# A change to a kernel

A Trainium2 kernel in raw Bass. Each change is traced through the code before it is run; then its result is given, and at the end why.

## The inputs

From the reference program:

~~~python
kernel_name = 'mk_recurrent_d4_jaxref_r8_28fdd6'
~~~

The reference program's inputs, by name, type and shape:

~~~text
L0_attn_x: float32 [4, 512, 128]
L0_attn_W_in: float32 [384, 128]
L0_attn_conv_w: float32 [192, 4]
L0_attn_conv_b: float32 [192]
L0_attn_W_gates: float32 [384, 192]
L0_attn_b_gates: float32 [384]
L0_attn_forget_base: float32 [192]
L0_attn_W_out: float32 [128, 192]
L0_ffn_weight: float32 [128, 128]
L0_ffn_disha: float32 [64, 128]
L1_attn_ln1_w: float32 [2, 128]
L1_attn_ln2_w: float32 [2, 128]
L1_attn_x_maa: float32 [2, 128]
L1_attn_w_maa: float32 [2, 128]
L1_attn_k_maa: float32 [2, 128]
L1_attn_v_maa: float32 [2, 128]
L1_attn_r_maa: float32 [2, 128]
L1_attn_g_maa: float32 [2, 128]
L1_attn_tm_w1: float32 [2, 128, 160]
L1_attn_tm_w2: float32 [2, 5, 32, 128]
L1_attn_td_w1: float32 [2, 128, 64]
L1_attn_td_w2: float32 [2, 64, 128]
L1_attn_time_decay: float32 [2, 2, 64]
L1_attn_time_first: float32 [2, 2, 64]
L1_attn_Wr: float32 [2, 128, 128]
L1_attn_Wk: float32 [2, 128, 128]
L1_attn_Wv: float32 [2, 128, 128]
L1_attn_Wo: float32 [2, 128, 128]
L1_attn_Wg: float32 [2, 128, 128]
L1_attn_gn_w: float32 [2, 128]
L1_attn_gn_b: float32 [2, 128]
L1_attn_ck_maa: float32 [2, 128]
L1_attn_cr_maa: float32 [2, 128]
L1_attn_cWk: float32 [2, 128, 384]
L1_attn_cWv: float32 [2, 384, 128]
L1_attn_cWr: float32 [2, 128, 128]
L1_attn_ln_out_w: float32 [128]
L1_ffn_Wqkv: float32 [6, 128, 3072]
L1_ffn_q_scale: float32 [6, 64]
L1_ffn_k_scale: float32 [6, 64]
L1_ffn_Wo: float32 [6, 1024, 128]
L1_ffn_ln_g: float32 [6, 128]
L1_ffn_ln_b: float32 [6, 128]
L1_ffn_W1: float32 [6, 128, 682]
L1_ffn_b1: float32 [6, 682]
L1_ffn_W2: float32 [6, 341, 128]
L1_ffn_b2: float32 [6, 128]
L2_attn_Wq: float32 [128, 128]
L2_attn_bq: float32 [128]
L2_attn_Wk: float32 [128, 128]
L2_attn_bk: float32 [128]
L2_attn_Wv: float32 [128, 128]
L2_attn_bv: float32 [128]
L2_attn_Wo: float32 [128, 128]
L2_attn_bo: float32 [128]
L2_ffn_gate_weight: float32 [16, 128]
L2_ffn_e_bias: float32 [16]
L2_ffn_gate_proj: float32 [16, 64, 128]
L2_ffn_up_proj: float32 [16, 64, 128]
L2_ffn_down_proj: float32 [16, 128, 64]
L3_attn_Wkqv: float32 [4, 128, 384]
L3_attn_Wm1: float32 [4, 128, 256]
L3_attn_bm1: float32 [4, 256]
L3_attn_Wm2: float32 [4, 128, 128]
L3_attn_bm2: float32 [4, 128]
L3_attn_gn_g: float32 [4, 128]
L3_attn_gn_b: float32 [4, 128]
L3_attn_Wf1: float32 [4, 128, 256]
L3_attn_bf1: float32 [4, 256]
L3_attn_Wf2: float32 [4, 256, 128]
L3_attn_bf2: float32 [4, 128]
L3_attn_ln_g: float32 [4, 128]
L3_attn_ln_b: float32 [4, 128]
L3_ffn_router_prob: float32 [4, 256, 4]
L3_ffn_norm_w: float32 [128]
L3_ffn_norm_b: float32 [128]
L3_ffn_q_w: float32 [128, 128]
L3_ffn_q_b: float32 [128]
L3_ffn_k_w: float32 [128, 128]
L3_ffn_k_b: float32 [128]
L3_ffn_v_w: float32 [128, 128]
L3_ffn_v_b: float32 [128]
L3_ffn_o_w: float32 [128, 128]
L3_ffn_o_b: float32 [128]
~~~

## The kernel

This version passes the check below. Parts that the changes do not touch are left out, as marked.

~~~python
from contextlib import ExitStack, contextmanager
import numpy as np
import concourse.bass as bass
from concourse import mybir
F32 = mybir.dt.float32
ALU = mybir.AluOpType
ACT = mybir.ActivationFunctionType
AX = mybir.AxisListType
P = 128
BATCH = 4
SEQ = 512
TOK = BATCH * SEQ
NSLAB = 20
LN_EPS = 1e-5
def offsets(parts):
    at, where = 0, {}
    for name, width in parts:
# ... lines 18 to 24 stand in the diff
            ("w_out0", P), ("w_out1", P), ("ffn", P), ("disha", P),
            ("conv_w", 8), ("conv_b", 2), ("b_forget", 2), ("b_inp", 2), ("forget_base", 2)]
RAISED = 1
@contextmanager
def phase(nc, names, raised=False):
# ... lines 30 to 40 left out
class Chain:
    def __init__(self, engine, sem, base=0, passed=None):
        self.engine, self.sem, self.base, self.n, self.passed = engine, sem, base, 0, passed
    def __call__(self, ins):
        ins.then_inc(self.sem, 1)
# ... lines 46 to 51 left out
def cols(b):
    return slice(b * SEQ, (b + 1) * SEQ)
RSQRT_SEED = 0x5F3759DF
def inverse_root(step, v, value, shifted, grown, root, done):
# ... lines 56 to 60 left out
        step(v.scalar_tensor_tensor(out=grown, in0=grown, scalar=-0.5, in1=root, op0=ALU.mult, op1=ALU.mult))
# ... lines 62 to 65 left out
def layer_norm(nc, m, src, dst, gamma=None, beta=None, tag="ln", groups=1):
    ps, cen, sq = m.psum, m.slab(NSLAB - 1), m.slab(NSLAB - 2)
    mean = m.mean if groups == 1 else m.mean_halves
    average = mean[:, 0:P:P // groups]
    n = 4 * groups
    stats = [m.slab(NSLAB - 3)[:, 8 * n * h:8 * n * h + 8 * n] for h in range(2)]
    with phase(nc, f"{tag}_mean {tag}_centred {tag}_squared {tag}_var {tag}_own {tag}_root {tag}_spread {tag}_normed") as (
            block, mean_ready, centred, squared, var_ready, own, root_ready, spread_ready, normed):
        def variance(h):
            return ps[:, 4 + 2 * h:6 + 2 * h, 0:n]
        def part(h, i):
            return stats[h][:, 2 * n * i:2 * n * i + 2 * n]
# ... lines 78 to 107 left out
            def roots(h):
                dve.wait_ge(var_ready, 2 * h + 2)
                value, shifted, grown, root = (part(h, i) for i in range(4))
                step(nc.vector.tensor_scalar(value.rearrange("p (b t) -> p b t", b=2), variance(h), LN_EPS, None, ALU.add))
                inverse_root(step, nc.vector, value, shifted, grown, root, root_ready)
# ... lines 113 to 128 left out
def spread_norm(nc, m, src, dst, gamma=None, beta=None, tag="ln", mean=None, refine=True):
    ps, cen, sq, step = m.psum, m.slab(NSLAB - 1), m.slab(NSLAB - 2), m.slab(NSLAB - 3)
    mean = m.mean if mean is None else mean
    with phase(nc, f"{tag}_mean {tag}_centred {tag}_squared {tag}_var {tag}_std {tag}_own {tag}_normed") as (
            block, mean_ready, centred, squared, var_ready, std_ready, own, normed):
        @block.tensor
        def _(pe):
            for b in range(BATCH):
                nc.tensor.matmul(ps[:, b, :], mean, src[:, cols(b)], start=True, stop=True).then_inc(mean_ready, 1)
            for b in range(BATCH):
                pe.wait_ge(squared, b + 1)
                nc.tensor.matmul(ps[:, 4 + b, :], mean, sq[:, cols(b)], start=True, stop=True).then_inc(var_ready, 1)
# ... lines 141 to 153 left out
        def _(dve):
# ... lines 155 to 158 left out
            for b in range(BATCH):
# ... lines 160 to 172 left out
                else:
                    nc.vector.scalar_tensor_tensor(out=out[:, cols(b)], in0=cen[:, cols(b)], scalar=gamma,
                                                   in1=sq[:, cols(b)], op0=ALU.mult, op1=ALU.mult).then_inc(normed, 1)
def add_product(nc, x, s, g, tag="residual"):
    with phase(nc, f"{tag}_gated") as (block, gated):
        @block.gpsimd
        def _(pool):
            for b in range(BATCH):
                nc.gpsimd.tensor_tensor(s[:, cols(b)], s[:, cols(b)], g[:, cols(b)], ALU.mult).then_inc(gated, 1)
        @block.vector
        def _(dve):
            for b in range(BATCH):
                dve.wait_ge(gated, b + 1)
                nc.vector.tensor_tensor(x[:, cols(b)], x[:, cols(b)], s[:, cols(b)], ALU.add)
class Memory:
    def __init__(self, nc, ctx):
        self.nc = nc
        self.slabs = ctx.enter_context(nc.sbuf_tensor("slabs", [P, NSLAB * TOK], F32))
        where, width = offsets(CONST_PARTS)
        self.const = ctx.enter_context(nc.sbuf_tensor("constants", [P, width], F32))
        self.psum = ctx.enter_context(nc.psum_tensor("psum", [P, 8, 512], F32))
        self.masks = ctx.enter_context(nc.sbuf_tensor("window_masks", [P, 320], F32))[:, :]
        self.weights = ctx.enter_context(nc.sbuf_tensor("weights", [P, 5632], F32))
        def constant(name, rows=P):
# ... lines 197 to 203 stand in the diff
def load(nc, pairs, tag):
    with phase(nc, f"{tag}_loaded") as (block, loaded):
        @block.sync
        def _(sp):
            for dst, src in pairs:
                sp.dma_start(dst, src).then_inc(loaded, 16)
            sp.wait_ge(loaded, 16 * len(pairs))
def block0(nc, m, ins, x):
    where, width = offsets(L0_PARTS)
    W = m.weights
    load(nc, [(W[:, 0:width], ins["L0"])], "l0")
    def w(name, a=0, n=None, rows=P):
        o, width = where[name]
        return W[0:rows, o + a:o + (a + n if n else width)]
    xn = m.slab(1)
    layer_norm(nc, m, x, xn, tag="l0ln")
    ps = m.psum
# ... lines 221 to 228 left out
    units = [(c, b) for c in range(2) for b in range(BATCH)]
# ... lines 230 to 267 left out
        def _(act):
            for n, (c, b) in enumerate(units):
                act.wait_ge(gate_product, n + 1)
                nc.scalar.activation(gate[0:HC, c, cols(b)], ps[0:HC, n, :], ACT.Gelu).then_inc(gate_done, 1)
            for b in range(BATCH):
                act.wait_ge(ffn_product, b + 1)
                nc.scalar.activation(ffn[:, cols(b)], ps[:, b, :], ACT.Tanh, scale=0.5).then_inc(tanh_done, 1)
# ... lines 275 to 277 left out
    with phase(nc, "gates_product gates_done rate_exp rate_ready rate_step alpha_ready alpha_sq beta_ready state_step") as (
# ... lines 279 to 290 left out
        def _(act):
# ... lines 292 to 306 left out
            for n, (c, b) in enumerate(units):
                act.wait_ge(alpha_sq, n + 1)
                nc.scalar.activation(beta[0:HC, c, cols(b)], beta[0:HC, c, cols(b)], ACT.Sqrt,
                                     bias=m.tiny[0:HC, 1:2]).then_inc(beta_ready, 1)
# ... lines 311 to 351 left out
    with phase(nc, "out_product out_step") as (block, out_product, out_step):
        @block.tensor
        def _(pe):
            for b in range(BATCH):
                nc.tensor.matmul(ps[:, b, :], w("w_out0", rows=HC), gate[0:HC, 0, cols(b)], start=True, stop=False)
                nc.tensor.matmul(ps[:, b, :], w("w_out1", rows=HC), gate[0:HC, 1, cols(b)],
                                 start=False, stop=True).then_inc(out_product, 1)
        @block.vector
        def _(dve):
            link = Chain(dve, out_step)
            for b in range(BATCH):
                dve.wait_ge(out_product, b + 1)
                link(nc.vector.scalar_tensor_tensor(out=ffn[:, cols(b)], in0=ffn[:, cols(b)], scalar=0.5, in1=ps[:, b, :],
                                                    op0=ALU.mult, op1=ALU.mult))
                link(nc.vector.tensor_tensor(x[:, cols(b)], x[:, cols(b)], ffn[:, cols(b)], ALU.add))
# ... lines 367 to 374 stand in the diff
WINDOW = 64
KEYS = WINDOW + REACH
STRIP = REACH + SEQ
HALF = HEADS1 // 2
PAIRS = HALF // 2
# ... lines 380 to 387 stand in the diff
    qBD = m.slab(7)[:, 256:1280].rearrange("p (n w h q) -> p n w h q", n=PAIRS, w=2, h=2)
    hA = m.slab(8, 2)[:, 0:BATCH * PADSEQ].rearrange("p (b t) -> p b t", b=BATCH)
    hB = m.slab(10, 2)[:, 0:BATCH * PADSEQ].rearrange("p (b t) -> p b t", b=BATCH)
# ... lines 391 to 432 stand in the diff
    cosines = m.slab(13)[:, 0:1024].rearrange("p (h d) -> p h d", d=HD1)
    sines = m.slab(13)[:, 1024:2048].rearrange("p (h d) -> p h d", d=HD1)
    roped = m.slab(14)[:, 0:1024].rearrange("p (h d) -> p h d", d=HD1)
    turned = m.slab(14)[:, 1024:2048].rearrange("p (n k q) -> p n k q", n=PAIRS, k=2)
# ... lines 437 to 440 left out
    logs, grown, root = (small[:, 16 + 16 * i:32 + 16 * i] for i in range(3))
# ... lines 442 to 445 left out
    kT = m.weights[:, 0:2 * PAIRS * STRIP].rearrange("p (c t) -> p c t", c=2 * PAIRS)
# ... lines 447 to 453 left out
    ROOT_STEPS, MAX_STEPS = 5, 2
    LIFT = 2.0 ** 20
    def place(u):
        tile, half = u // 2, u % 2
# ... lines 458 to 473 stand in the diff
                if u >= 4:
                    sp.wait_ge(pv_product, u - 3)
                sp.dma_start(v[u % 4][:, 1, :], tile_v[u % 4][REACH:P, :]).then_inc(moved[u % 4], 16)
                sp.dma_start(v[u % 4][REACH:KEYS, 0, :], tile_v[u % 4][0:WINDOW, :]).then_inc(moved[u % 4], 16)
                if t:
# ... lines 479 to 489 stand in the diff
                for i, name in enumerate(("q", "k")):
                    last = nc.tensor.matmul(ps[:, i, :], tokens, w(name, 512 * half, 512), start=True, stop=True)
                last.then_inc(qk_product, 1)
            def turn_queries(u):
# ... lines 494 to 498 left out
                last.then_inc(qT_product, 1)
            def turn_keys(u):
# ... lines 501 to 504 left out
                last.then_inc(kT_product, 1)
            def values(u):
                b, t, half = place(u)
# ... lines 508 to 513 left out
            def score(u):
                b, t, half = place(u)
# ... lines 516 to 572 left out
        def _(act):
            def square(u):
                act.wait_ge(qk_product, u + 1)
                if u >= 1:
                    act.wait_ge(root_step, ROOT_STEPS * (u - 1) + 1)
                nc.scalar.activation(squares, QK, ACT.Square).then_inc(squared, 1)
# ... lines 579 to 583 left out
            def copy_context(u):
                tile, half = u // 2, u % 2
# ... lines 586 to 590 left out
            def copy_keys(u):
                b, t, half = place(u)
# ... lines 593 to 621 left out
            for i in range(UNITS + 6):
# ... lines 623 to 636 left out
                if 0 <= i - 3 < UNITS:
                    copy_values(i - 3)
                if 0 <= i - 1 < UNITS:
# ... lines 640 to 648 stand in the diff
                    dve.wait_ge(probs_ready, u)
                nc.vector.reciprocal(inverse, denom).then_inc(inverted, 1)
            def residual(u):
                b, t, half = place(u)
                dve.wait_ge(out_product, u // 2 + 1)
                at = slice(t * P + 1, t * P + 1 + P)
                nc.vector.tensor_tensor(hB[:, b, at], hA[:, b, at], OUT, ALU.add).then_inc(resid_done, 1)
            def sum_squares(u):
                step = Chain(dve, root_step, ROOT_STEPS * u)
                dve.wait_ge(squared, u + 1)
                step(nc.vector.tensor_reduce(sums, squares, axis=AX.X, op=ALU.add))
                nc.vector.tensor_scalar(sums, sums, 1e-24, None, ALU.max).then_inc(root_step, 1)
            def normalise(u):
                step = Chain(dve, root_step, ROOT_STEPS * u + 2)
# ... lines 663 to 666 left out
                if u >= 1:
                    dve.wait_ge(rope_done, 4 * u)
                scale = root.rearrange("p (h o) -> p h o", o=1).broadcast_to([P, 16, HD1])
                nc.vector.tensor_tensor(normed, QK, scale, ALU.mult).then_inc(unit_normed, 1)
            def rope(u, side, done):
                dve.wait_ge(rope_done, 4 * u + 2 * side + 2)
                if u >= 1:
                    dve.wait_ge(kT_product if side else qT_product, u)
                at = slice(8 * side, 8 * side + 8)
                swapped = sines[:, at, :].rearrange("p h (s i) -> p h s i", s=2)[:, :, ::-1, :]
                nc.vector.tensor_tensor(roped[:, at, :].rearrange("p h (s i) -> p h s i", s=2),
                                        cosines[:, at, :].rearrange("p h (s i) -> p h s i", s=2), swapped, ALU.add).then_inc(done, 1)
            def mask_scores(u):
                b, t, half = place(u)
                dve.wait_ge(score_product, u + 1)
                if u >= 1:
                    dve.wait_ge(exp_done, u)
                src = ps[:, 4:6, 0:4 * KEYS].rearrange("p b (n k j) -> p b n k j", n=2, k=2)
                if t == 0:
                    for k in range(2):
                        shape = mask[k].rearrange("p (o r j) -> p o r j", o=1, r=1).broadcast_to([P, 2, 2, KEYS])
                        last = nc.vector.tensor_tensor(masked.rearrange("p (b n k) j -> p b n k j", b=2, n=2)[:, :, :, k, :],
                                                       src[:, :, :, k, :], shape, ALU.add)
                else:
                    shape = mask[1].rearrange("p (o r j) -> p o r j", o=1, r=1).broadcast_to([P, 2, 4, KEYS])
                    last = nc.vector.tensor_tensor(masked.rearrange("p (b n) j -> p b n j", b=2), SCORES, shape, ALU.add)
                last.then_inc(masked_step, 1)
                dve.wait_ge(masked_step, MAX_STEPS * u + 1)
# ... lines 695 to 703 stand in the diff
                if 0 <= i - 2 < UNITS:
                    rope(i - 2, 1, k_roped)
                if 0 <= i - 3 < UNITS:
# ... lines 707 to 716 left out
        def _(pool):
            def finish_probs(u):
                pool.wait_ge(inverted, u + 1)
                scale = inverse.rearrange("p (n o) -> p n o", o=1).broadcast_to([P, GROUPED, KEYS])
                nc.gpsimd.tensor_tensor(probs, probs, scale, ALU.mult).then_inc(probs_ready, 1)
            def rope(u):
                b, t, half = place(u)
                pool.wait_ge(unit_normed, u + 1)
                for side in range(2):
                    at = slice(8 * side, 8 * side + 8)
                    if u >= 1:
                        pool.wait_ge(q_roped if side == 0 else k_roped, u)
                    for k, out in ((0, cosines), (1, sines)):
                        table = tables[:, t, 2 * side + k:2 * side + k + 1, :].broadcast_to([P, 8, HD1])
                        nc.gpsimd.tensor_tensor(out[:, at, :], normed[:, at, :], table, ALU.mult).then_inc(rope_done, 1)
            for i in range(UNITS + 3):
                if i >= 3:
# ... lines 734 to 796 stand in the diff
R_PARTS = [("tm_w1", 5 * MIX), ("tm_w2", P), ("tm_w2_last", P), ("td_w1", DECAY), ("td_w2", P), ("Wr", P), ("Wk", P),
           ("Wv", P), ("Wg", P), ("Wo", P), ("cWk", 3 * P), ("cWv", 3 * P), ("cWr", P), ("ln1_w", 1), ("ln2_w", 1),
           ("x_maa", 1), ("w_maa", 1), ("k_maa", 1), ("v_maa", 1), ("r_maa", 1), ("g_maa", 1), ("time_decay", 1),
           ("time_first", 1), ("gn_w", 1), ("gn_b", 1), ("ck_maa", 1), ("cr_maa", 1), ("ln_out_w", 1)]
def by_batch(a):
    return a.rearrange("p (b t) -> p b t", b=BATCH)
def recurrent_network(nc, m, ins, xn, s_out):
    where, width = offsets(R_PARTS)
    W = m.weights[:, 0:width]
    h, y, sx, mixes, mix_last = (m.slab(i) for i in (3, 4, 5, 6, 7))
    decay, k, v, r, gate, out = (m.slab(i) for i in (9, 10, 11, 12, 13, 14))
    def w(name, a=0, n=None, rows=slice(0, P)):
        o, width = where[name]
        return W[rows, o + a:o + (a + n if n else width)]
    with phase(nc, "copied masks_loaded") as (block, copied, masks_loaded):
        @block.sync
        def _(sp):
            sp.dma_start(m.weights[:, LEVEL_MASKS:LEVEL_MASKS + P * len(MASKED_LEVELS)], ins["levels"]).then_inc(masks_loaded, 16)
            sp.wait_ge(masks_loaded, 16)
        @block.vector
        def _(dve):
            nc.vector.tensor_copy(h, xn)
# ... lines 819 to 833 left out
        def _(dve):
            yb, sb = by_batch(y), by_batch(sx)
            nc.vector.tensor_scalar(sb[:, :, 0:1], yb[:, :, 0:1], -1.0, None, ALU.mult)
            for b in range(BATCH):
                nc.vector.tensor_tensor(sb[:, b, 1:SEQ], yb[:, b, 0:SEQ - 1], yb[:, b, 1:SEQ], ALU.subtract)
def token_mix(nc, m, w, y, sx, mixes, mix_last, outs):
    ps = m.psum
# ... lines 841 to 843 left out
        def _(dve):
            for b in range(BATCH):
                nc.vector.scalar_tensor_tensor(out=xxx[:, cols(b)], in0=sx[:, cols(b)], scalar=w("x_maa"),
                                               in1=y[:, cols(b)], op0=ALU.mult, op1=ALU.add).then_inc(xxx_ready, 1)
        @block.tensor
        def _(pe):
            for b in range(BATCH):
                pe.wait_ge(xxx_ready, b + 1)
                nc.tensor.matmul(ps[:, 2 * b, :], w("tm_w1", 0, 4 * MIX), xxx[:, cols(b)], start=True, stop=True)
                nc.tensor.matmul(ps[0:MIX, 2 * b + 1, :], w("tm_w1", 4 * MIX, MIX), xxx[:, cols(b)],
                                 start=True, stop=True).then_inc(mix_product, 1)
        @block.scalar
        def _(act):
            for b in range(BATCH):
                act.wait_ge(mix_product, b + 1)
                nc.scalar.activation(mixes[:, cols(b)], ps[:, 2 * b, :], ACT.Tanh)
                nc.scalar.activation(mix_last[0:MIX, cols(b)], ps[0:MIX, 2 * b + 1, :], ACT.Tanh).then_inc(mix_done, 1)
# ... lines 861 to 863 left out
    units = [(f, b) for f in range(5) for b in range(BATCH)]
# ... lines 865 to 928 left out
        def _(pool):
            for n, (f, b) in enumerate(units):
                x = mixed[f % 2][:, cols(b)]
                pool.wait_ge(scaled, n + 1)
                nc.gpsimd.tensor_tensor(x, x, y[:, cols(b)], ALU.add).then_inc(mixed_ready, 1)
# ... lines 934 to 954 left out
    ps = m.psum
# ... lines 956 to 960 left out
    at = 0
# ... lines 962 to 1091 left out
    ps = m.psum
    with phase(nc, "gated wo_product") as (block, gated, wo_product):
        @block.gpsimd
        def _(pool):
            for b in range(BATCH):
                nc.gpsimd.tensor_tensor(out[:, cols(b)], out[:, cols(b)], gate[:, cols(b)], ALU.mult).then_inc(gated, 1)
        @block.tensor
        def _(pe):
            for b in range(BATCH):
                pe.wait_ge(gated, b + 1)
                nc.tensor.matmul(ps[:, b, :], w("Wo"), out[:, cols(b)], start=True, stop=True).then_inc(wo_product, 1)
        @block.vector
        def _(dve):
            for b in range(BATCH):
                dve.wait_ge(wo_product, b + 1)
                nc.vector.scalar_tensor_tensor(out=h[:, cols(b)], in0=ps[:, b, :], scalar=0.5, in1=h[:, cols(b)],
                                               op0=ALU.mult, op1=ALU.add)
def channel_mix(nc, m, w, y, sx, h):
    ps = m.psum
    kx, rx, sig = m.slab(6), m.slab(7), m.slab(8)
    hidden = [m.slab(9 + c) for c in range(3)]
# ... lines 1113 to 1174 left out
def full_attention(nc, m, xn, out, w, heads, scale, top, key_slab, query_slab, mask=None):
    ps = m.psum
    dh, groups = P // heads, heads // 4
    width = dh + 1
# ... lines 1179 to 1190 left out
    normed = m.slab(19)[:, 512:1024].rearrange("p (c q) -> p c q", c=4)
    spread = m.slab(19)[:, 1024:1536].rearrange("p (c q) -> p c q", c=4)
    tops = m.slab(19)[:, 1536:1856].rearrange("p (n d) -> p n d", n=8)
    inverse = m.slab(19)[:, 1856:1856 + present]
    first = [sum(len(quad) for quad in quads[:g]) for g in range(Q + 1)]
# ... lines 1196 to 1219 left out
        def _(act):
            for n in range(groups * BATCH):
                act.wait_ge(projected, 2 * n + 1)
                nc.scalar.activation(keys[:, n // BATCH, cols(n % BATCH)], ps[:, 2 * n % 6, :], ACT.Identity,
                                     bias=w["bk"](n // BATCH)).then_inc(key_copied, 1)
# ... lines 1225 to 1236 left out
        def _(pool):
            nc.gpsimd.memset(m.slab(19)[:, 1024:1536], 0.0)
# ... lines 1239 to 1371 left out
            def finish(s):
                dve.wait_ge(out_product, s + 1)
                if top:
                    nc.vector.tensor_scalar(out[:, s * P:s * P + P], ps[:, 7, 0:P], w["bo"], None, ALU.add).then_inc(out_done, 1)
                else:
                    nc.vector.scalar_tensor_tensor(out=out[:, cols(s)], in0=ps[:, 7, :], scalar=w["bo"], in1=mask,
                                                   op0=ALU.add, op1=ALU.mult).then_inc(out_done, 1)
# ... lines 1379 to 1416 left out
EXPERTS, GROUPS, PICKED_GROUPS, PICKED = 16, 4, 2, 4
M_PARTS = [("router", EXPERTS), ("gate", 8 * P), ("up", 8 * P), ("down", 8 * P), ("rows", 8 * P), ("e_bias", TOK // P * EXPERTS)]
def experts(nc, m, w, xn, g_out):
    ps = m.psum
# ... lines 1421 to 1480 left out
    units = [(b, c) for b in range(BATCH) for c in range(8)]
# ... lines 1482 to 1490 left out
                last = nc.tensor.matmul(ps[:, 6 + b % 2, :], w("down", c * P, P), acts[n % 4], start=(c == 0), stop=(c == 7))
# ... lines 1492 to 1497 left out
                nc.tensor.matmul(ps[:, bank + 1, :], w("up", c * P, P), xn[:, cols(b)], start=True, stop=True)
                nc.tensor.matmul(ps[:, bank + 2, :], w("rows", c * P, P)[0:EXPERTS, :], combineT[0:EXPERTS, cols(b)],
                                 start=True, stop=True).then_inc(expert_product, 1)
# ... lines 1501 to 1517 left out
        def _(dve):
            for n in range(len(units)):
                dve.wait_ge(silu_done, n + 1)
                bank = 3 * (n % 2)
                nc.vector.tensor_tensor(acts[n % 4], acts[n % 4], ps[:, bank + 1, :], ALU.mult).then_inc(act_step, 1)
                dve.wait_ge(act_step, n + 1)
                nc.vector.tensor_tensor(acts[n % 4], acts[n % 4], ps[:, bank + 2, :], ALU.mult).then_inc(act_ready, 1)
def rank_before(link, v, rank, value, cmp, n):
    for d in range(1, n):
        lo, hi = slice(0, n - d), slice(d, n)
# ... lines 1528 to 1532 left out
    where, _ = offsets(parts)
    def w(name, a=0, n=None, rows=slice(0, P)):
        o, width = where[name]
        return W[rows, o + a:o + (a + n if n else width)]
    return w
def block2(nc, m, ins, x):
    xn, g, s = m.slab(1), m.slab(2), m.slab(3)
# ... lines 1540 to 1542 left out
    layer_norm(nc, m, x, xn, tag="l2ln")
    wa, wm = columns_of(WA, A_PARTS), columns_of(WM, M_PARTS)
    weights = {"q": lambda c: wa("q2", c * P, P), "k": lambda c: wa("k2", c * P, P), "v": wa("v2"), "o": lambda c: wa("o2", c * P, P), "pick": wa("pick2"),
               "v_row": wa("v_row2", rows=slice(0, 1)), "bq": lambda c: wa("bq2", c, 1), "bk": lambda c: wa("bk2", c, 1),
               "bo": wa("bo2")}
# ... lines 1548 to 1551 left out
S_PARTS = [("k", P), ("q", P), ("v", P), ("m1", 2 * P), ("m2", P), ("f1", 2 * P), ("f2", 2 * P), ("bm1", 2), ("bm2", 1),
           ("gn_g", 1), ("gn_b", 1), ("bf1", 2), ("bf2", 1), ("ln_g", 1), ("ln_b", 1)]
N_PARTS = [("q3", 2 * P), ("k3", 2 * P), ("v3", P), ("o3", 3 * P), ("v_row3", P), ("bq3", 2), ("bk3", 2), ("bo3", 1), ("pick3", 4),
           ("norm_w", 1), ("norm_b", 1)]
def retention_network(nc, m, ins, xn, s_out):
    W = m.weights[:, 0:offsets(S_PARTS)[1]]
# ... lines 1558 to 1562 left out
        def _(sp):
            sp.dma_start(m.slab(5), ins["falloff"]).then_inc(falloff_loaded, 16)
            sp.wait_ge(falloff_loaded, 16)
        @block.vector
        def _(dve):
            nc.vector.tensor_copy(h, xn)
# ... lines 1569 to 1576 left out
        def _(dve):
            nc.vector.tensor_copy(s_out, h)
def retention(nc, m, w, falloff, h, r, batch):
    ps = m.psum
# ... lines 1581 to 1648 left out
    ps = m.psum
    a, y = m.slab(6), m.slab(7)
    stats = m.slab(8)[:, 0:64]
# ... lines 1652 to 1705 left out
    hidden = [m.slab(8), m.slab(9)]
    units = [(b, c) for b in range(BATCH) for c in range(2)]
# ... lines 1708 to 1713 left out
                nc.tensor.matmul(ps[:, n % 4, :], w("f1", c * P, P), y[:, cols(b)], start=True, stop=True).then_inc(f1_product, 1)
# ... lines 1715 to 1719 left out
        def _(act):
            for n, (b, c) in enumerate(units):
                act.wait_ge(f1_product, n + 1)
                nc.scalar.activation(hidden[c][:, cols(b)], ps[:, n % 4, :], ACT.Gelu, bias=w("bf1", c, 1)).then_inc(gelu_done, 1)
        @block.vector
        def _(dve):
            for b in range(BATCH):
                dve.wait_ge(f2_product, b + 1)
                nc.vector.scalar_tensor_tensor(out=r[:, cols(b)], in0=ps[:, 4 + b, :], scalar=w("bf2"), in1=y[:, cols(b)],
                                               op0=ALU.add, op1=ALU.add)
def nested_attention(nc, m, ins, xn, g_out):
    W = m.slab(3)[:, 0:offsets(N_PARTS)[1]]
    w = columns_of(W, N_PARTS)
    nested, normed = m.slab(4)[:, 0:SEQ], m.slab(5)
# ... lines 1734 to 1737 left out
        def _(dve):
            for b in range(BATCH):
                nc.vector.tensor_tensor(normed[:, cols(b)], normed[:, cols(b)], nested, ALU.mult)
    weights = {"q": lambda c: w("q3", c * P, P), "k": lambda c: w("k3", c * P, P), "v": w("v3"), "o": lambda c: w("o3", c * P, P), "pick": w("pick3"),
# ... lines 1742 to 1746 left out
        def _(dve):
            for b in range(BATCH):
                nc.vector.tensor_tensor(g_out[:, cols(b)], g_out[:, cols(b)], xn[:, cols(b)], ALU.add).then_inc(x_added, 1)
        @block.scalar
        def _(act):
            for b in range(BATCH):
                act.wait_ge(x_added, b + 1)
                nc.scalar.activation(g_out[:, cols(b)], g_out[:, cols(b)], ACT.Silu)
def block3(nc, m, ins, x):
    xn, g, s = m.slab(1), m.slab(2), m.slab(4)
    layer_norm(nc, m, x, xn, tag="l3ln")
# ... lines 1758 to 1760 left out
def block1(nc, m, ins, x):
    xn = m.slab(1)
    spread_norm(nc, m, x, xn, tag="l1ln", refine=False)
# ... lines 1764 to 1768 left out
def build_program(nc, ins, out, blocks=(0, 1, 2, 3)):
    with ExitStack() as ctx:
# ... lines 1771 to 1775 left out
        with phase(nc, "stored") as (block, stored):
            @block.sync
            def _(sp):
                sp.dma_start(out, x).then_inc(stored, 16)
                sp.wait_ge(stored, 16)
def pack(parts, arrays):
    where, width = offsets(parts)
    out = np.zeros((P, width), np.float32)
    for name, a in arrays.items():
        at, w = where[name]
        assert a.shape[1] == w, (name, a.shape, w)
        out[:a.shape[0], at:at + w] = a
    return out
def chunk_cols(v, n):
    return v.reshape(n, -1).T
def constants():
    block = np.kron(np.eye(2), np.ones((64, 64)))
    tiny = np.zeros((P, 4))
# ... lines 1794 to 1800 stand in the diff
    inv_freq = (f(1.0) / f(10000.0) ** (half / f(HD1))).astype(f)
    t = np.arange(SEQ, dtype=f)
    freqs = np.concatenate([t[:, None] * inv_freq[None, :]] * 2, -1)
    base = (half + f(0.4 * HD1)) / f(1.4 * HD1)
    scale = base[None, :] ** ((t - SEQ // 2) / f(REACH // 2))[:, None]
    scale = np.concatenate([scale, scale], -1).astype(f)
    sign = np.where(np.arange(HD1) < HD1 // 2, f(1), f(-1))
    inv = f(1.0) / scale
    cos, sin = np.cos(freqs), np.sin(freqs) * sign
    kinds = np.stack([a.astype(f) for a in (cos * scale, sin * scale, cos * inv, sin * inv)], 1)
    return f(1024) * kinds.reshape(4, P, 4, HD1).transpose(1, 0, 2, 3).reshape(P, -1)
def window_masks():
    q, k = np.arange(P)[:, None] % WINDOW, np.arange(KEYS)[None, :]
    seen = (q <= k) & (k <= q + REACH)
# ... lines 1815 to 1832 stand in the diff
def level_masks():
    j, i = np.arange(P)[:, None], np.arange(P)[None, :]
    return np.concatenate([(j // (2 * n) == i // (2 * n)) & (j // n % 2 == 0) & (i // n % 2 == 1) for n in MASKED_LEVELS],
# ... lines 1836 to 1855 left out
    rows = spread_rows(a, 8)
    last = np.zeros((P, P), a.dtype)
    last[64:96] = rows[0:32, 0:P]
    return np.concatenate([rows, last], axis=1)
# ... lines 1860 to 1869 left out
def expert_pack(i):
    p = "L2_ffn_"
    rows = np.kron(np.eye(EXPERTS), np.ones((1, 64)))
    down = i[p + "down_proj"].transpose(0, 2, 1).reshape(8, P, P).transpose(1, 0, 2).reshape(P, -1)
    return pack(M_PARTS, {
        "router": i[p + "gate_weight"].T, "gate": i[p + "gate_proj"].reshape(-1, P).T, "up": i[p + "up_proj"].reshape(-1, P).T,
        "down": down, "rows": rows, "e_bias": np.tile(i[p + "e_bias"][None], (P, TOK // P))})
# ... lines 1877 to 1897 left out
def lay_out(i):
    h = HID
    arrays = {"x": i["L0_attn_x"].reshape(TOK, P).T, "const": constants()}
# ... lines 1901 to 1909 left out
    arrays["rotary"], arrays["masks"] = rotary_tables(), window_masks()
    arrays["levels"] = level_masks()
    arrays["R"] = np.stack([recurrent_layer(i, n) for n in range(2)])
# ... lines 1913 to 1919 stand in the diff
    from concourse.bass_utils import run_bass_kernel_spmd
    arrays = lay_out({k: np.asarray(v) for k, v in inputs.items()})
    nc = bacc.Bacc("TRN2", target_bir_lowering=False, num_devices=1)
    ins = {k: nc.dram_tensor(k, v.shape, F32, kind="ExternalInput").ap() for k, v in arrays.items()}
    out = nc.dram_tensor("out", (P, TOK), F32, kind="ExternalOutput").ap()
    build_program(nc, ins, out)
    r = run_bass_kernel_spmd(nc, [arrays], core_ids=[0])
    return np.ascontiguousarray(r.results[0]["out"].T).reshape(BATCH, SEQ, P)
~~~

## The check

Each version is built for the chip and then run in the instruction-level simulator with its race detector on. The run must end, and the outputs must be finite and agree with the reference within bounds. A version can fail by a data race, a semaphore race, a deadlock, NaN or inf, wrong values, a read of memory that it has not written, or a refusal by the build. The simulator fills memory that was never written with NaN and refuses most reads of bytes that still belong to an earlier tile.

## Change 1, to the kernel above

~~~diff
--- before.py
+++ after.py
@@ -18,7 +18,7 @@
         where[name] = (at, width)
         at += width
     return where, at
-CONST_PARTS = [("mean", P), ("ident", P), ("halves", P), ("mean_halves", P), ("tiny", 4), ("ones_row", P)]
+CONST_PARTS = [("mean", P), ("ident", P), ("centre", P), ("mean_halves", P), ("tiny", 4), ("ones_row", P)]
 HID = 192
 HC = 96
 L0_PARTS = [("w_gate", HID), ("w_x", HID), ("w_gates0", 2 * HID), ("w_gates1", 2 * HID),
@@ -197,7 +197,7 @@
             at, n = where[name]
             return self.const[0:rows, at:at + n]
         self.mean, self.ident = constant("mean"), constant("ident")
-        self.halves, self.mean_halves = constant("halves"), constant("mean_halves")
+        self.centre, self.mean_halves = constant("centre"), constant("mean_halves")
         self.tiny, self.ones_row = constant("tiny"), constant("ones_row", 1)
     def slab(self, i, n=1):
         return self.slabs[:, i * TOK:(i + n) * TOK]
@@ -367,8 +367,9 @@
 HEADS1, HD1 = 16, 64
 PADSEQ = SEQ + 1
 FF1 = 341
-F1_PARTS = [("q", HEADS1 * HD1), ("k", HEADS1 * HD1), ("v", HEADS1 * HD1), ("out", HEADS1 * HD1), ("up", 6 * P), ("down", 3 * P),
-            ("scales", 4 * HD1), ("ln_g", 1), ("ln_b", 1), ("b_up", 6), ("b_down", 1)]
+F1_ATTENTION = [("q", HEADS1 * HD1), ("k", HEADS1 * HD1), ("v", HEADS1 * HD1), ("out", HEADS1 * HD1), ("scales", 4 * HD1)]
+F1_FORWARD = [("up", 6 * P), ("down", 3 * P), ("ln_g", 1), ("ln_b", 1), ("b_up", 6), ("b_down", 1)]
+F1_LAYERS = 6
 FF1_ROWS = [P, P, FF1 - 2 * P]
 REACH = 32
 MASKED = -2.0 ** 120
@@ -380,8 +381,10 @@
 UNITS = 2 * (TOK // P)
 GROUPED = 2 * PAIRS
 def local_transformer(nc, m, ins, xn, g_out):
-    where, width = offsets(F1_PARTS)
+    where, width = offsets(F1_ATTENTION + F1_FORWARD)
     W = m.slab(2, 3)[:, 0:width]
+    for_attention = W[:, 0:offsets(F1_ATTENTION)[1]]
+    for_forward = W[:, offsets(F1_ATTENTION)[1]:width]
     angles = m.slab(5)[:, 0:1024].rearrange("p (t k d) -> p t k d", t=4, k=4)
     tables = m.slab(5)[:, 1024:2048].rearrange("p (t k d) -> p t k d", t=4, k=4)
     shifted = m.slab(6, 2)[:, 0:BATCH * STRIP].rearrange("p (b t) -> p b t", b=BATCH)
@@ -391,42 +394,40 @@
     def w(name, a=0, n=None, rows=P):
         o, width = where[name]
         return W[0:rows, o + a:o + (a + n if n else width)]
-    with phase(nc, "tables_loaded residual_padded") as (block, tables_loaded, residual_padded):
+    with phase(nc, "tables_loaded copied") as (block, tables_loaded, copied):
         @block.sync
         def _(sp):
+            sp.dma_start(for_attention, ins["F1A"][F1_LAYERS - 1]).then_inc(tables_loaded, 16)
             sp.dma_start(m.slab(5)[:, 0:1024], ins["rotary"]).then_inc(tables_loaded, 16)
             sp.dma_start(m.masks[:, 0:2 * KEYS], ins["masks"]).then_inc(tables_loaded, 16)
-            sp.wait_ge(tables_loaded, 32)
-        @block.vector
-        def _(dve):
-            nc.vector.memset(hA[:, :, 0:1], 0.0)
+            sp.wait_ge(tables_loaded, 48)
+        @block.vector
+        def _(dve):
+            by_batch = xn.rearrange("p (b t) -> p b t", b=BATCH)
             nc.vector.memset(hB[:, :, 0:1], 0.0)
-            nc.vector.tensor_copy(hA[:, :, 1:PADSEQ], xn.rearrange("p (b t) -> p b t", b=BATCH))
+            nc.vector.memset(hA[:, :, 0:1], 0.0).then_inc(copied, 1)
+            nc.vector.tensor_copy(hA[:, :, 1:PADSEQ], by_batch).then_inc(copied, 1)
+            dve.wait_ge(copied, 2)
+            for b in range(BATCH):
+                for half, start in ((slice(0, 64), 1), (slice(64, P), 0)):
+                    nc.vector.tensor_copy(shifted[half, b, REACH:STRIP], hA[half, b, start:start + SEQ])
+            dve.wait_ge(tables_loaded, 48)
+            by_side = w("scales").rearrange("p (o n) -> p o n", o=1).broadcast_to([P, 4, 4 * HD1])
+            nc.vector.tensor_tensor(tables.rearrange("p t k d -> p t (k d)"), angles.rearrange("p t k d -> p t (k d)"), by_side, ALU.mult)
         @block.gpsimd
         def _(pool):
+            nc.gpsimd.memset(m.weights[:, 0:2 * PAIRS * STRIP].rearrange("p (c t) -> p c t", c=2 * PAIRS)[:, :, 0:REACH], 0.0)
             nc.gpsimd.memset(shifted[:, :, 0:REACH], 0.0)
             nc.gpsimd.memset(m.slab(7)[:, 256:1280], 0.0)
             nc.gpsimd.memset(m.slab(16, 2), 0.0)
-    with nc.Fori(0, 6) as layer:
-        with phase(nc, "layer_loaded tables_scaled") as (block, layer_loaded, tables_scaled):
-            @block.sync
-            def _(sp):
-                sp.dma_start(W, ins["F1"][bass.ds(layer, 1)].rearrange("l p n -> (l p) n")).then_inc(layer_loaded, 16)
-            @block.vector
-            def _(dve):
-                dve.wait_ge(layer_loaded, 16)
-                scale = w("scales").rearrange("p (o n) -> p o n", o=1).broadcast_to([P, 4, 4 * HD1])
-                nc.vector.tensor_tensor(tables.rearrange("p t k d -> p t (k d)"), angles.rearrange("p t k d -> p t (k d)"),
-                                        scale, ALU.mult)
-        windowed_attention(nc, m, w, tables, shifted, qBD, hA, hB)
-        shift_tokens(nc, hB, m.slab(12))
-        layer_norm(nc, m, m.slab(12), m.slab(13), w("ln_g"), w("ln_b"), tag="f1")
-        gated_feed_forward(nc, m, w, m.slab(13), hB, hA)
+    with nc.Fori(0, F1_LAYERS) as layer:
+        windowed_attention(nc, m, ins, layer, w, for_forward, tables, shifted, qBD, hA, hB)
+        gated_feed_forward(nc, m, ins, layer, w, for_attention, angles, tables, shifted, hB, hA)
     with phase(nc, "silu_done") as (block, silu_done):
         @block.scalar
         def _(act):
             nc.scalar.activation(g_out.rearrange("p (b t) -> p b t", b=BATCH), hA[:, :, 1:PADSEQ], ACT.Silu)
-def windowed_attention(nc, m, w, tables, shifted, qBD, hA, hB):
+def windowed_attention(nc, m, ins, layer, w, for_forward, tables, shifted, qBD, hA, hB):
     ps = m.psum
     squares = m.slab(12)[:, 0:1024].rearrange("p (h d) -> p h d", d=HD1)
     normed = m.slab(12)[:, 1024:2048].rearrange("p (h d) -> p h d", d=HD1)
@@ -458,16 +459,17 @@
         return tile // 4, tile % 4, half
     def moves(u):
         return 16 * sum(2 if place(n)[1] == 0 else 3 for n in range(u % 4, u + 1, 4))
-    with phase(nc, "strip_ready qk_product qT_product kT_product v_product score_product pT_product pv_product out_product "
+    with phase(nc, "forward_loaded qk_product qT_product kT_product v_product score_product pT_product pv_product out_product "
                    "squared logged rooted kT_copied qT_copied v_copied exp_done pT_copied context_copied "
                    "root_step unit_normed k_roped q_roped masked_step shift_ready inverted resid_done "
-                   "rope_done probs_ready padded moved0 moved1 moved2 moved3") as (
-            block, strip_ready, qk_product, qT_product, kT_product, v_product, score_product, pT_product, pv_product, out_product,
+                   "rope_done probs_ready moved0 moved1 moved2 moved3") as (
+            block, forward_loaded, qk_product, qT_product, kT_product, v_product, score_product, pT_product, pv_product, out_product,
             squared, logged, rooted, kT_copied, qT_copied, v_copied, exp_done, pT_copied, context_copied,
             root_step, unit_normed, k_roped, q_roped, masked_step, shift_ready, inverted, resid_done,
-            rope_done, probs_ready, padded, *moved):
+            rope_done, probs_ready, *moved):
         @block.sync
         def _(sp):
+            sp.dma_start(for_forward, ins["F1F"][bass.ds(layer, 1)].rearrange("l p n -> (l p) n")).then_inc(forward_loaded, 16)
             for u in range(UNITS):
                 b, t, half = place(u)
                 sp.wait_ge(v_copied, u + 1)
@@ -479,11 +481,11 @@
                     sp.dma_start(v[u % 4][0:REACH, 0, :], tile_v[(u - 2) % 4][P - REACH:P, :]).then_inc(moved[u % 4], 16)
             for n in range(4):
                 sp.wait_ge(moved[n], moves(UNITS - 4 + n))
+            sp.wait_ge(forward_loaded, 16)
         @block.tensor
         def _(pe):
             def project(u):
                 b, t, half = place(u)
-                pe.wait_ge(strip_ready, 2 * b + 2)
                 if u >= 1:
                     pe.wait_ge(unit_normed, u)
                 tokens = shifted[:, b, REACH + t * P:REACH + t * P + P]
@@ -640,9 +642,6 @@
                     copy_queries(i - 1)
         @block.vector
         def _(dve):
-            def fill_strip(b):
-                for half, start in ((slice(0, 64), 1), (slice(64, P), 0)):
-                    nc.vector.tensor_copy(shifted[half, b, REACH:STRIP], hA[half, b, start:start + SEQ]).then_inc(strip_ready, 1)
             def total(u):
                 dve.wait_ge(exp_done, u + 1)
                 if u >= 1:
@@ -695,9 +694,6 @@
                 nc.vector.tensor_reduce(tops, masked, axis=AX.X, op=ALU.max).then_inc(masked_step, 1)
                 dve.wait_ge(masked_step, MAX_STEPS * u + 2)
                 nc.vector.tensor_scalar(shifts, tops, -8.0, None, ALU.mult).then_inc(shift_ready, 1)
-            for b in range(BATCH):
-                fill_strip(b)
-            nc.vector.memset(kT[:, :, 0:REACH], 0.0).then_inc(padded, 1)
             for i in range(UNITS + 7):
                 if 0 <= i - 4 < UNITS:
                     total(i - 4)
@@ -734,63 +730,144 @@
                     finish_probs(i - 3)
                 if i < UNITS:
                     rope(i)
-def shift_tokens(nc, src, dst):
-    with phase(nc, "shifted") as (block, shifted):
-        @block.vector
-        def _(dve):
-            for half, start in ((slice(0, 64), 1), (slice(64, P), 0)):
-                nc.vector.tensor_copy(dst[half, :].rearrange("p (b t) -> p b t", b=BATCH), src[half, :, start:start + SEQ])
-def gated_feed_forward(nc, m, w, x, resid, out):
+def gated_feed_forward(nc, m, ins, layer, w, prefetched, angles, tables, shifted, resid, out):
     ps = m.psum
-    hidden = [m.slab(14), m.slab(15), m.slab(12)]
+    moved, x, hidden = m.slab(12), m.slab(13), [m.slab(14), m.slab(15), m.slab(12)]
     gates = m.slab(17).rearrange("p (k t) -> p k t", k=4)
+    cen, sq, stats = m.slab(19), m.slab(18), m.slab(7)[:, 1280:1344]
     units = [(b, c) for b in range(BATCH) for c in range(3)]
-    with phase(nc, "up_product gelu_done hidden_ready down_product down_added") as (
-            block, up_product, gelu_done, hidden_ready, down_product, down_added):
+    with phase(nc, "next_loaded shift_done centred squared cen_copied var_ready own root_ready spread_ready scaled normed "
+                   "up_product gelu_done hidden_ready down_product down_added") as (
+            block, next_loaded, shift_done, centred, squared, cen_copied, var_ready, own, root_ready, spread_ready, scaled, normed,
+            up_product, gelu_done, hidden_ready, down_product, down_added):
+        def part(i, b):
+            lo, hi = (0, 4) if b == 0 else (4, 16)
+            return stats[:, 16 * i + lo:16 * i + hi]
+        @block.sync
+        def _(sp):
+            sp.dma_start(prefetched, ins["F1A"][bass.ds(layer, 1)].rearrange("l p n -> (l p) n")).then_inc(next_loaded, 16)
         @block.tensor
         def _(pe):
-            def down(b):
-                pe.wait_ge(hidden_ready, 3 * b + 3)
-                if b >= 2:
-                    pe.wait_ge(down_added, b - 1)
-                for c in range(3):
-                    rows = FF1_ROWS[c]
-                    last = nc.tensor.matmul(ps[:, 6 + b % 2, :], w("down", c * P, P, rows), hidden[c][0:rows, cols(b)],
-                                            start=(c == 0), stop=(c == 2))
-                last.then_inc(down_product, 1)
-            for n, (b, c) in enumerate(units):
+            def centre(b):
+                pe.wait_ge(shift_done, 2 * b + 2)
+                nc.tensor.matmul(ps[:, b, :], m.centre, moved[:, cols(b)], start=True, stop=True).then_inc(centred, 1)
+            def variance(b):
+                pe.wait_ge(squared, b + 1)
+                for t in range(4):
+                    at = slice(b * SEQ + t * P, b * SEQ + t * P + P)
+                    last = nc.tensor.matmul(ps[:, 6 + min(b, 1), 4 * b + t:4 * b + t + 1], sq[:, at], m.mean[:, 0:1], start=True, stop=True)
+                last.then_inc(var_ready, 1)
+            def spread(b):
+                pe.wait_ge(root_ready, min(b, 1) + 1)
+                if b >= 1:
+                    pe.wait_ge(scaled, b)
+                for t in range(4):
+                    root = stats[:, 48 + 4 * b + t:49 + 4 * b + t].broadcast_to([P, P])
+                    last = nc.tensor.matmul(ps[:, 7, t * P:t * P + P], root, m.ident, start=True, stop=True)
+                last.then_inc(spread_ready, 1)
+            def up(n):
+                b, c = units[n]
+                pe.wait_ge(normed, b + 1)
                 if n >= 3:
                     pe.wait_ge(hidden_ready, n - 2)
+                else:
+                    pe.wait_ge(cen_copied, BATCH)
                 rows, bank = FF1_ROWS[c], 2 * (n % 3)
                 nc.tensor.matmul(ps[0:rows, bank + 1, :], w("up", (3 + c) * P, rows), x[:, cols(b)], start=True, stop=True)
                 nc.tensor.matmul(ps[0:rows, bank, :], w("up", c * P, rows), x[:, cols(b)],
                                  start=True, stop=True).then_inc(up_product, 1)
-                if n >= 3 and n % 3 == 1:
+            def down(b):
+                pe.wait_ge(hidden_ready, 3 * b + 3)
+                if b >= 1:
+                    pe.wait_ge(down_added, b)
+                for c in range(3):
+                    rows = FF1_ROWS[c]
+                    last = nc.tensor.matmul(ps[:, 6, :], w("down", c * P, P, rows), hidden[c][0:rows, cols(b)],
+                                            start=(c == 0), stop=(c == 2))
+                last.then_inc(down_product, 1)
+            centre(0)
+            centre(1)
+            variance(0)
+            centre(2)
+            centre(3)
+            spread(0)
+            for b in range(1, BATCH):
+                variance(b)
+            for n, (b, c) in enumerate(units):
+                up(n)
+                if c == 0 and b + 1 < BATCH:
+                    spread(b + 1)
+                if c == 1 and b >= 1:
                     down(b - 1)
             down(BATCH - 1)
         @block.scalar
         def _(act):
-            for n, (b, c) in enumerate(units):
-                rows = FF1_ROWS[c]
+            def square(b):
+                act.wait_ge(centred, b + 1)
+                nc.scalar.activation(sq[:, cols(b)], ps[:, b, :], ACT.Square).then_inc(squared, 1)
+                nc.scalar.activation(cen[:, cols(b)], ps[:, b, :], ACT.Copy).then_inc(cen_copied, 1)
+            def bias(b):
+                act.wait_ge(scaled, b + 1)
+                nc.scalar.activation(x[:, cols(b)], cen[:, cols(b)], ACT.Identity, bias=w("ln_b")).then_inc(normed, 1)
+            def gelu(n):
+                rows = FF1_ROWS[units[n][1]]
                 act.wait_ge(up_product, n + 1)
                 if n >= 4:
                     act.wait_ge(hidden_ready, n - 3)
                 nc.scalar.activation(gates[0:rows, n % 4, :], ps[0:rows, 2 * (n % 3) + 1, :], ACT.Gelu,
-                                     bias=w("b_up", 3 + c, 1, rows)).then_inc(gelu_done, 1)
-        @block.vector
-        def _(dve):
-            def finish(b):
-                dve.wait_ge(down_product, b + 1)
-                nc.vector.scalar_tensor_tensor(out=out[:, b, 1:PADSEQ], in0=ps[:, 6 + b % 2, :], scalar=w("b_down"),
-                                               in1=resid[:, b, 1:PADSEQ], op0=ALU.add, op1=ALU.add).then_inc(down_added, 1)
+                                     bias=w("b_up", 3 + units[n][1], 1, rows)).then_inc(gelu_done, 1)
+            nc.scalar.preload_act_table_set("gelu_and_others")
+            for b in range(BATCH):
+                square(b)
+            bias(0)
             for n, (b, c) in enumerate(units):
+                gelu(n)
+                if c == 1 and b + 1 < BATCH:
+                    bias(b + 1)
+        @block.vector
+        def _(dve):
+            step = Chain(dve, own)
+            def shift(b):
+                for half, start in ((slice(0, 64), 1), (slice(64, P), 0)):
+                    nc.vector.tensor_copy(moved[half, cols(b)], resid[half, b, start:start + SEQ]).then_inc(shift_done, 1)
+            def roots(first):
+                value, shifted_down, grown, root = (part(i, first) for i in range(4))
+                dve.wait_ge(var_ready, BATCH if first else 1)
+                step(nc.vector.tensor_scalar(value, ps[:, 6 + first, 4 * first:4 * first + (12 if first else 4)], LN_EPS, None, ALU.add))
+                inverse_root(step, nc.vector, value, shifted_down, grown, root, root_ready)
+            def scale(b):
+                dve.wait_ge(spread_ready, b + 1)
+                dve.wait_ge(cen_copied, b + 1)
+                nc.vector.scalar_tensor_tensor(out=cen[:, cols(b)], in0=cen[:, cols(b)], scalar=w("ln_g"),
+                                               in1=ps[:, 7, :], op0=ALU.mult, op1=ALU.mult).then_inc(scaled, 1)
+            def gated(n):
+                b, c = units[n]
                 rows = FF1_ROWS[c]
                 dve.wait_ge(gelu_done, n + 1)
                 nc.vector.scalar_tensor_tensor(out=hidden[c][0:rows, cols(b)], in0=ps[0:rows, 2 * (n % 3), :],
                                                scalar=w("b_up", c, 1, rows), in1=gates[0:rows, n % 4, :],
                                                op0=ALU.add, op1=ALU.mult).then_inc(hidden_ready, 1)
-                if n >= 3 and c == 2:
+            def finish(b):
+                dve.wait_ge(down_product, b + 1)
+                nc.vector.scalar_tensor_tensor(out=out[:, b, 1:PADSEQ], in0=ps[:, 6, :], scalar=w("b_down"),
+                                               in1=resid[:, b, 1:PADSEQ], op0=ALU.add, op1=ALU.add).then_inc(down_added, 1)
+                dve.wait_ge(down_added, b + 1)
+                for half, start in ((slice(0, 64), 1), (slice(64, P), 0)):
+                    nc.vector.tensor_copy(shifted[half, b, REACH:STRIP], out[half, b, start:start + SEQ])
+            for b in range(BATCH):
+                shift(b)
+            roots(0)
+            scale(0)
+            roots(1)
+            for n, (b, c) in enumerate(units):
+                gated(n)
+                if c == 0 and b + 1 < BATCH:
+                    scale(b + 1)
+                if c == 2 and b >= 1:
                     finish(b - 1)
+            dve.wait_ge(next_loaded, 16)
+            by_side = w("scales").rearrange("p (o n) -> p o n", o=1).broadcast_to([P, 4, 4 * HD1])
+            nc.vector.tensor_tensor(tables.rearrange("p t k d -> p t (k d)"), angles.rearrange("p t k d -> p t (k d)"), by_side, ALU.mult)
             finish(BATCH - 1)
 MIX = 32
 DECAY = 64
@@ -1794,7 +1871,7 @@
     tiny[:, 0] = LN_EPS
     tiny[:, 1] = 1e-6
     return pack(CONST_PARTS, {
-        "mean": np.full((P, P), 1.0 / P), "ident": np.eye(P), "halves": block, "mean_halves": block / 64, "tiny": tiny, "ones_row": np.ones((1, P))})
+        "mean": np.full((P, P), 1.0 / P), "ident": np.eye(P), "centre": np.eye(P) - 1.0 / P, "mean_halves": block / 64, "tiny": tiny, "ones_row": np.ones((1, P))})
 def rotary_tables():
     f = np.float32
     half = np.arange(0, HD1, 2, dtype=f)
@@ -1815,18 +1892,20 @@
     return np.concatenate([np.where(s, 0, MASKED) for s in (seen & (k >= REACH), seen)], 1).astype(np.float32)
 def pad_cols(a, n):
     return np.concatenate([a, np.zeros((a.shape[0], n - a.shape[1]), a.dtype)], 1)
-def local_layer(i, n):
+def local_attention_layer(i, n):
     inner = HEADS1 * HD1
     wq, wk, wv = (i["L1_ffn_Wqkv"][n][:, c * inner:(c + 1) * inner] for c in range(3))
     qs, ks = i["L1_ffn_q_scale"][n], i["L1_ffn_k_scale"][n]
+    return pack(F1_ATTENTION, {
+        "q": wq, "k": wk, "v": wv, "out": i["L1_ffn_Wo"][n].reshape(8, P, P).transpose(1, 0, 2).reshape(P, -1),
+        "scales": np.tile(np.concatenate([qs, qs, ks, ks])[None], (P, 1))})
+def local_forward_layer(i, n):
     up = i["L1_ffn_W1"][n]
     b_up = i["L1_ffn_b1"][n]
     chunks = [slice(h * FF1 + c * P, h * FF1 + min((c + 1) * P, FF1)) for h in range(2) for c in range(3)]
-    return pack(F1_PARTS, {
-        "q": wq, "k": wk, "v": wv, "out": i["L1_ffn_Wo"][n].reshape(8, P, P).transpose(1, 0, 2).reshape(P, -1),
+    return pack(F1_FORWARD, {
         "up": np.concatenate([pad_cols(up[:, c], P) for c in chunks], 1),
         "down": np.concatenate([np.pad(i["L1_ffn_W2"][n][c], ((0, P - (c.stop - c.start)), (0, 0))) for c in chunks[:3]], 1),
-        "scales": np.tile(np.concatenate([qs, qs, ks, ks])[None], (P, 1)),
         "ln_g": i["L1_ffn_ln_g"][n][:, None], "ln_b": i["L1_ffn_ln_b"][n][:, None],
         "b_up": np.stack([np.pad(b_up[c], (0, P - (c.stop - c.start))) for c in chunks], 1),
         "b_down": i["L1_ffn_b2"][n][:, None]})
@@ -1913,7 +1992,8 @@
     arrays["A2"], arrays["M2"] = attention_pack(i), expert_pack(i)
     arrays["S3"] = np.stack([retention_pack(i, n) for n in range(RETAIN_LAYERS)])
     arrays["N3"], arrays["nested"], arrays["falloff"] = nested_pack(i), nested_mask(), retention_falloff()
-    arrays["F1"] = np.stack([local_layer(i, n) for n in range(6)])
+    arrays["F1A"] = np.stack([local_attention_layer(i, (n + 1) % F1_LAYERS) for n in range(F1_LAYERS)])
+    arrays["F1F"] = np.stack([local_forward_layer(i, n) for n in range(F1_LAYERS)])
     return {k: np.ascontiguousarray(v) for k, v in arrays.items()}
 def kernel(**inputs):
     import concourse.bacc as bacc
~~~

### Trace

1. The hunks, in order:
 - `CONST_PARTS`, `Memory` and `constants()`: `halves` becomes `centre`, same width P, filled with `np.eye(P) - 1.0 / P`.
 - `F1_PARTS` is split into `F1_ATTENTION` and `F1_FORWARD`; `W` (slabs 2-4) gets two column views.
 - The `local_transformer` prologue loads attention weights, copies to `hA`, fills `shifted`, scales `tables`, and zeroes the kT pad on GpSimd. The loop calls two functions.
 - `windowed_attention`: `strip_ready` and `padded` go, `forward_loaded` comes, with a DMA into `for_forward`; `fill_strip` and the kT memset go.
 - `shift_tokens` and the call to `layer_norm` go. `gated_feed_forward` now holds shift, norm, feed-forward, strip fill and prefetch: slabs 7, 12-15, 17-19, PSUM banks 0-7, 16 semaphores.
 - Packing becomes `F1A` (rotated by one layer) and `F1F`.

2. Widths. `F1_ATTENTION` is 4·1024 + 256 = 4352; `F1_FORWARD` is 768 + 384 + 1 + 1 + 6 + 1 = 1161; the sum 5513 fits in 3·2048 = 6144. `F1A[n]` holds layer (n+1)%6. The prologue loads `F1A[5]`, which is layer 0; trip 0 prefetches `F1A[0]`, layer 1; trip 5 prefetches layer 0 again, unused. The rotation is right.

3. Prologue. The `hA` pad memset and copy each increment `copied`; `dve.wait_ge(copied, 2)` precedes the copies to `shifted`, whose upper half reads from column 0, the pad. `tables` waits for 48, three DMAs of 16. GpSimd zeroes `shifted[:, :, 0:REACH]` while VectorE writes `REACH:STRIP`: disjoint. `shifted` covers 4·544 = 2176 columns, so it takes 128 of slab 7, below qBD at 256.

4. Removed waits in attention. `strip_ready` ordered the strip fill against `project`. The fill now ends in an earlier phase, either the prologue or `finish` of the preceding layer. The kT pad is zeroed once; `STRIP` is `REACH + SEQ`, and the writer `copy_keys` is left out, so whether columns 0:REACH stay zero cannot be read in full. Uses of `padded` or `halves` in unprinted lines also cannot be seen. `forward_loaded` is waited for by SP before the phase closes, ahead of the reads of `up`.

5. Feed-forward memory. `moved` is slab 12, also `hidden[2]`; `gated(2)` writes it after `gelu_done` 3, hence after `up(2)`, issued after all centres, and matmuls complete in order. `stats` at slab 7 columns 1280:1344 starts just after qBD. `roots(0)` uses columns 16i+0:4, `roots(1)` 16i+4:16; the root row starts at 48, matching `48 + 4 * b + t` in `spread`.

6. Norm arithmetic. `centre` gives x minus its mean. The variance matmul has `sq[:, at]` stationary and `m.mean[:, 0:1]` moving, so tokens fall on partitions, one column per t. `spread` has the root broadcast as stationary and `ident` moving: out[m, n] = root[n]. That is the needed layout in [P, 512].

7. PSUM banks by hand. `centre(b)` writes banks 0-3. `variance(b)` writes bank `6 + min(b, 1)`, columns `4 * b + t`: b = 0 bank 6 columns 0-3; b = 1 bank 7 columns 4-7; b = 2 bank 7 columns 8-11; b = 3 bank 7 columns 12-15. `spread(b)` writes `ps[:, 7, t * P:t * P + P]`, all 512 columns of bank 7. `down` uses bank 6, `up` banks 0-5. Bank 7 is thus shared between variance 1-3 and every spread.

8. Is bank 7 ordered between them? The PE order is centre(0), centre(1), variance(0), centre(2), centre(3), `spread(0)`, then `for b in range(1, BATCH): variance(b)`. `spread(0)` fills bank 7 and raises `spread_ready` to 1. VectorE then runs `scale(0)`, which waits for `spread_ready` 1 and `cen_copied` 1 and reads `ps[:, 7, :]`, columns 4-15 included.

9. What holds `variance(1)` until that read ends? Its only wait is `pe.wait_ge(squared, b + 1)`, value 2. ScalarE raises `squared` from `square(1)`, which depends on `centred` 2 alone. Neither `scaled` nor anything else VectorE raises after `scale(0)` reaches it. `scaled` is waited for only by `bias` and by `spread(b)` with b ≥ 1, and the first such spread comes after all three variances. The last VectorE event PE has seen is `root_ready` 1, from `roots(0)`, before `scale(0)`. So the write of bank 7 columns 4-7 and the read of the whole bank are unordered.

10. The overlap is concrete. While PE waited on `root_ready`, ScalarE had time to go on to later squares. After `spread(0)`, PE can issue `variance(1)` at once, just when `scale(0)` starts. The same bytes are involved: a late read finds variances where roots belonged. The Trainium skill on PSUM says a TensorE write and a VectorE read of one bank and quadrant at once raise `PSUM_COLLISION` and the hardware does not stall; here a bank guard is missing. The twelve one-column matmuls of variances 1-3 all lie in this window.

11. Later bank 7 uses. `roots(1)` follows `var_ready` 4; `spread(1)` waits for `root_ready` 2 and `scaled` 1, so it overwrites variances already read. `spread(2)` waits for `scaled` 2. Those are closed. Bank 6: `down(0)` waits for `hidden_ready` 3, after `roots(0)`; `down(1)` waits for `down_added` 1.

12. Deadlock check. `up(0)` waits for `normed` 1, from `bias(0)`, from `scaled` 1, from `spread(0)`: no cycle. At n = 3, `up(3)` needs `normed` 2 and `hidden_ready` 1; ScalarE gives `bias(1)` after `gelu(1)`, VectorE gives `scale(1)` after `gated(0)`, and `spread(1)` follows `up(0)`. At n = 4, `down(0)` needs `hidden_ready` 3, from `gated(2)`, already fed by `up(2)`. At the end, `finish(3)` follows `down(3)`. Everything moves.

13. Other accesses. `finish` writes `shifted` after its own `down_added` wait, and nothing in the phase reads `shifted`. `cen` is copied by ScalarE, scaled after `cen_copied`, and read by `bias` after `scaled`. The prefetch touches only attention columns; `tables` waits for `next_loaded` 16. These hold.

14. Weighing: the unseen lines of step 4 leave some doubt, but step 9 is a missing order on every schedule: `variance(1)`-`variance(3)` write bank 7 while `scale(0)` reads `spread(0)` from it. It arises in the first layer's first feed-forward. The race detector should report it before any comparison of outputs, which could also be wrong. The forecast is a data race on PSUM bank 7.

Verdict before the run: it fails with a data race (chance of passing: 4 in 100).

### Result

The version failed with a data race.

~~~text
PsumBankConflict: PSUM bank conflict (core 0): DVE READ(psum) and the earlier PE WRITE(psum) both use PSUM bank 7, partitions 0-31, and nothing orders them: the earlier instruction is PE instruction #1635 and engine DVE is only synchronized with PE instructions through #1624.
Prior Instruction I-5806 :  PE Matmult out=[dt.float32@psum_set+3598:[[4096, 128], [1, 1]]] in=[dt.float32@constants_set:[[644, 128], [1, 1]], dt.float32@slabs_set+38656:[[40960, 128], [1, 128]]] start_tensor_calc=True stop_tensor_calc=True tile_size=(128, 128) tile_position=(0, 0) 
Current Instruction I-5984 : DVE TensorScalarPtr wait:S[cen_copied]>=1 out=[dt.float32@slabs_set+38912:[[40960, 128], [1, 512]]] in=[dt.float32@slabs_set+38912:[[40960, 128], [1, 512]], dt.float32@slabs_set+9600:[[40960, 128], [1, 1]], dt.float32@psum_set+3584:[[4096, 128], [1, 512]]] op0=AluOpType.mult reverse0=False op1=AluOpType.mult reverse1=False apply_transpose=False is_tensor_scalar_addr=False is_scalar_tensor_tensor=True is_tensor_tensor_scan=False negate_second_output=False  update:S[scaled]++1
~~~

## Trying a fix

Step 9 found it. The PE write at 3598 = 7·512 + 14 is `variance(3)`, t = 2, whose `sq` offset is 38656. The DVE read of 512 columns from 3584 is `scale(0)`. PE must wait for `scaled` 1 before any of variances 1-3; one wait covers all twelve matmuls.

~~~diff
--- before.py
+++ after.py
@@ -792,4 +792,5 @@
             centre(3)
             spread(0)
+            pe.wait_ge(scaled, 1)
             for b in range(1, BATCH):
                 variance(b)
~~~

`scale(0)` itself raises `scaled` to 1, so its read of bank 7 ends before `variance(1)` is issued. It needs only `spread_ready` 1 and `cen_copied` 1, and all centres are issued earlier, so no cycle forms. Later increments of `scaled` follow later spreads. The later uses of banks 6 and 7 keep their waits. The remaining risk is a second fault that this stop hid, in the rest of the phase or in left-out lines. Chance of passing: 86 in 100.

The patched version passed the check.

The run confirms that the patched version passes the check; it was not run on a chip. The patch cures the fault and gives up the overlap of variances 1-3 with `scale(0)`. The wait is needed with the banks and the order as they stand. With variances 1-3 and the read in `roots(1)` moved to bank 6, `root_ready` 1, already awaited in `spread(0)`, would order them after the read in `roots(0)`; that placement was not run.

## Why change 1 failed

The rule is in the message: two engines use one bank and nothing orders the accesses. Before the change the norm ran in `layer_norm`, a phase of its own with variances in banks 4-7; its spread is in left-out lines. The Trainium skill on PSUM says such a pair, when it overlaps in time, raises `PSUM_COLLISION` without stalling, so on a chip the run can end with an error and the read can return wrong data.

The trace in hindsight. The forecast was right, and step 9 decided it. Step 7's column map fits the reported write. That write is one of the twelve matmuls counted in step 10, and it is listed as the earlier access, so the read came late, as step 10 allowed. Step 4's doubts rested on left-out lines about the kT pad and old names; the patched version leaves those lines unchanged and passes, which settles them for the simulator.

To carry over. When a merged phase gives one PSUM bank to two uses, check that any two accesses by different engines to the same bank and 32-partition quadrant are ordered, directly or through other waits, whichever columns are touched. Here the next TensorE write had to come after the last VectorE read of the earlier use.
